# A change to a kernel

A Trainium2 kernel in Tile. Each change is traced through the code before it is run; then its result is given, and at the end why.

## The reference

~~~python
import numpy as np
import jax
import jax.numpy as jnp
def _softmax(x, axis=-1):
    return jax.nn.softmax(x, axis=axis)
def _gelu(x):
    return jax.nn.gelu(x, approximate=True)
def _silu(x):
    return jax.nn.silu(x)
def _sigmoid(x):
    return jax.nn.sigmoid(x)
def _layernorm(x, axis=-1, eps=1e-05):
    m = jnp.mean(x, axis=axis, keepdims=True)
    v = jnp.var(x, axis=axis, keepdims=True)
    return (x - m) / jnp.sqrt(v + eps)
def _scatter_add(tgt, idx, src, axis=0):
    return tgt.at[idx].add(src)
def _segment_sum(src, seg, n):
    return jax.ops.segment_sum(src, seg, n)
kernel_name = 'mk_macaron_d1_jaxref_r4_72aa84'
def setup_inputs(seed: int=0):
    np.random.seed(seed)
    _w = jnp.asarray
    def _L0_attn_setup():
        import jax, jax.numpy as jnp
        import numpy as np
        B, S, D = (2, 512, 512)
        N_HEADS, N_KV_HEADS = (16, 4)
        HEAD_DIM = D // N_HEADS
        def _apply_rope(xh, positions):
            Dh = xh.shape[-1]
            half = Dh // 2
            freqs = 1.0 / 10000.0 ** (jnp.arange(half, dtype=jnp.float32) / half)
            angles = positions[:, None].astype(jnp.float32) * freqs[None, :]
            cos, sin = (jnp.cos(angles), jnp.sin(angles))
            xp = xh.reshape(*xh.shape[:-1], half, 2)
            x0, x1 = (xp[..., 0], xp[..., 1])
            r0 = x0 * cos - x1 * sin
            r1 = x0 * sin + x1 * cos
            return jnp.stack([r0, r1], axis=-1).reshape(xh.shape)
        key = jax.random.key(seed)
        ks = jax.random.split(key, 5)
        x = jax.random.normal(ks[0], (B, S, D), dtype=jnp.float32)
        W_q = jax.random.normal(ks[1], (D, D), dtype=jnp.float32) * 0.02
        W_k = jax.random.normal(ks[2], (D, N_KV_HEADS * HEAD_DIM), dtype=jnp.float32) * 0.02
        W_v = jax.random.normal(ks[3], (D, N_KV_HEADS * HEAD_DIM), dtype=jnp.float32) * 0.02
        W_o = jax.random.normal(ks[4], (D, D), dtype=jnp.float32) * 0.02
        return {'x': x, 'W_q': W_q, 'W_k': W_k, 'W_v': W_v, 'W_o': W_o}
    _L0_attn_in = _L0_attn_setup()
    def _L0_ffn_setup():
        import jax, jax.numpy as jnp
        import numpy as np
        def _sparsify_2to4(h):
            B, S, I = h.shape
            g = h.reshape(B, S, I // 4, 4)
            a = jnp.abs(g)
            _, idx = jax.lax.top_k(a, 2)
            pos = jnp.arange(4)
            mask = (pos == idx[..., 0:1]) | (pos == idx[..., 1:2])
            return (g * mask.astype(g.dtype)).reshape(B, S, I)
        key = jax.random.key(seed)
        k1, k2, k3, k4 = jax.random.split(key, 4)
        B, S, H, I = (4, 512, 512, 2048)
        x = jax.random.normal(k1, (B, S, H), dtype=jnp.float32)
        w_gate = jax.random.normal(k2, (H, I), dtype=jnp.float32) / np.sqrt(H)
        w_up = jax.random.normal(k3, (H, I), dtype=jnp.float32) / np.sqrt(H)
        w_down = jax.random.normal(k4, (I, H), dtype=jnp.float32) / np.sqrt(I)
        return {'x': x, 'w_gate': w_gate, 'w_up': w_up, 'w_down': w_down}
    _L0_ffn_in = _L0_ffn_setup()
    _d = {'L0_attn_x': _L0_attn_in['x'], 'L0_attn_W_q': _L0_attn_in['W_q'], 'L0_attn_W_k': _L0_attn_in['W_k'], 'L0_attn_W_v': _L0_attn_in['W_v'], 'L0_attn_W_o': _L0_attn_in['W_o'], 'L0_ffn_w_gate': _L0_ffn_in['w_gate'], 'L0_ffn_w_up': _L0_ffn_in['w_up'], 'L0_ffn_w_down': _L0_ffn_in['w_down']}
    _x0 = _d['L0_attn_x']
    _d['L0_attn_x'] = jax.random.normal(jax.random.fold_in(jax.random.key(seed), 1), (8, 512, 512), dtype=_x0.dtype)
    del _x0
    return _d
def reference(L0_attn_x, L0_attn_W_q, L0_attn_W_k, L0_attn_W_v, L0_attn_W_o, L0_ffn_w_gate, L0_ffn_w_up, L0_ffn_w_down):
    def _L0_attn_ref(x, W_q, W_k, W_v, W_o):
        import jax, jax.numpy as jnp
        import numpy as np
        B, S, D = (2, 512, 512)
        N_HEADS, N_KV_HEADS = (16, 4)
        HEAD_DIM = D // N_HEADS
        def _apply_rope(xh, positions):
            Dh = xh.shape[-1]
            half = Dh // 2
            freqs = 1.0 / 10000.0 ** (jnp.arange(half, dtype=jnp.float32) / half)
            angles = positions[:, None].astype(jnp.float32) * freqs[None, :]
            cos, sin = (jnp.cos(angles), jnp.sin(angles))
            xp = xh.reshape(*xh.shape[:-1], half, 2)
            x0, x1 = (xp[..., 0], xp[..., 1])
            r0 = x0 * cos - x1 * sin
            r1 = x0 * sin + x1 * cos
            return jnp.stack([r0, r1], axis=-1).reshape(xh.shape)
        b, s, d = x.shape
        positions = jnp.arange(s)
        rep = N_HEADS // N_KV_HEADS
        Q = (x @ W_q).reshape(b, s, N_HEADS, HEAD_DIM).transpose(0, 2, 1, 3)
        K = (x @ W_k).reshape(b, s, N_KV_HEADS, HEAD_DIM).transpose(0, 2, 1, 3)
        V = (x @ W_v).reshape(b, s, N_KV_HEADS, HEAD_DIM).transpose(0, 2, 1, 3)
        Qr = _apply_rope(Q, positions)
        K_rep = jnp.tile(K, (1, rep, 1, 1))
        V_rep = jnp.tile(V, (1, rep, 1, 1))
        Kr = _apply_rope(K_rep, positions)
        scores = jnp.einsum('bhqd,bhkd->bhqk', Qr, Kr) / HEAD_DIM ** 0.5
        weights = jax.nn.softmax(scores, axis=-1)
        out = jnp.einsum('bhqk,bhkd->bhqd', weights, V_rep)
        out = out.transpose(0, 2, 1, 3).reshape(b, s, d)
        return out @ W_o
    def _L0_ffn_ref(x, w_gate, w_up, w_down):
        import jax, jax.numpy as jnp
        import numpy as np
        def _sparsify_2to4(h):
            B, S, I = h.shape
            g = h.reshape(B, S, I // 4, 4)
            a = jnp.abs(g)
            _, idx = jax.lax.top_k(a, 2)
            pos = jnp.arange(4)
            mask = (pos == idx[..., 0:1]) | (pos == idx[..., 1:2])
            return (g * mask.astype(g.dtype)).reshape(B, S, I)
        h = jax.nn.silu(jnp.einsum('bsh,hi->bsi', x, w_gate)) * jnp.einsum('bsh,hi->bsi', x, w_up)
        h_sparse = _sparsify_2to4(h)
        return jnp.einsum('bsi,ih->bsh', h_sparse, w_down)
    x = L0_attn_x
    x = x + 0.5 * _L0_ffn_ref(_layernorm(x, axis=-1), L0_ffn_w_gate, L0_ffn_w_up, L0_ffn_w_down)
    x = x + _L0_attn_ref(_layernorm(x, axis=-1), L0_attn_W_q, L0_attn_W_k, L0_attn_W_v, L0_attn_W_o)
    x = x + 0.5 * _L0_ffn_ref(_layernorm(x, axis=-1), L0_ffn_w_gate, L0_ffn_w_up, L0_ffn_w_down)
    return x
_drawn_inputs = setup_inputs
def setup_inputs(seed=0):
    import zlib
    import numpy as np
    out = dict(_drawn_inputs(seed))
    spreads = {}
    factors = {'L0_attn_W_q': 8.0, 'L0_attn_W_k': 8.0, 'L0_attn_W_v': 5.002, 'L0_attn_W_o': 5.093}
    for name, (base, spread) in spreads.items():
        noise = np.random.default_rng([zlib.crc32(name.encode()), seed]).standard_normal(out[name].shape)
        drawn = base * np.exp(spread * noise) if base else spread * noise
        out[name] = jnp.asarray(drawn.astype(out[name].dtype))
    for name, factor in factors.items():
        out[name] = (out[name] * factor).astype(out[name].dtype)
    return out
~~~

## The kernel

This version passes the check below. Parts that the changes do not touch are left out, as marked.

~~~python
import math
from collections import deque
from contextlib import ExitStack
from functools import partial
import concourse.bass as bass
import concourse.tile as tile
from concourse import mybir
from concourse._compat import with_exitstack
from concourse.masks import make_identity
FP = mybir.dt.float32
BF = mybir.dt.bfloat16
AF = mybir.ActivationFunctionType
ALU = mybir.AluOpType
AX = mybir.AxisListType
PSUM = bass.MemoryType.PSUM
P = 128
N_HEADS, N_KV, HD = 16, 4, 32
EPS = 1e-5
SWAP = [i ^ 1 for i in range(32)]
QUARTERS = 16
@with_exitstack
def macaron_block(
# ... lines 23 to 33 left out
):
    nc = tc.nc
    B, S, D = x.shape
    ND = D // P
    NT = S // P
    NCH = w_gu.shape[0]
    KV = N_KV * HD
    HALF = S // 2
    const = ctx.enter_context(tc.tile_pool(name="const", bufs=1))
    dram = ctx.enter_context(tc.tile_pool(name="dram", bufs=1, space=bass.MemoryType.DRAM))
    xp = ctx.enter_context(tc.tile_pool(name="xp", bufs=1))
    xtp = ctx.enter_context(tc.tile_pool(name="xtp", bufs=2))
    hp = ctx.enter_context(tc.tile_pool(name="hp", bufs=3))
    ep = ctx.enter_context(tc.tile_pool(name="ep", bufs=2))
    tp = ctx.enter_context(tc.tile_pool(name="tp", bufs=2))
    wgp = ctx.enter_context(tc.tile_pool(name="wgp", bufs=QUARTERS))
    cp = ctx.enter_context(tc.tile_pool(name="cp", bufs=2))
    wdp = ctx.enter_context(tc.tile_pool(name="wdp", bufs=3))
    sp = ctx.enter_context(tc.tile_pool(name="sp", bufs=1))
    wap = ctx.enter_context(tc.tile_pool(name="wap", bufs=1))
    qkvp = ctx.enter_context(tc.tile_pool(name="qkvp", bufs=1))
    pp = ctx.enter_context(tc.tile_pool(name="pp", bufs=2))
    xnp = ctx.enter_context(tc.tile_pool(name="xnp", bufs=4))
    work = ctx.enter_context(tc.tile_pool(name="work", bufs=2))
    small = ctx.enter_context(tc.tile_pool(name="small", bufs=3))
    ps_mm = ctx.enter_context(tc.tile_pool(name="ps_mm", bufs=1, space=PSUM))
    ps_sc = ctx.enter_context(tc.tile_pool(name="ps_sc", bufs=1, space=PSUM))
    ps_acc = ctx.enter_context(tc.tile_pool(name="ps_acc", bufs=1, space=PSUM))
    ctx.enter_context(tc.manual_schedule())
    tokens = []
    for b in range(B):
        between = [dram.tile([S, D], FP, name=f"x{i}_{b}") for i in (1, 2)]
        tokens.append([x[b], *between, out[b]])
    def load_x(b, i):
        xb = xp.tile([P, NT, D], FP, tag="x", name="x")
        for t in range(NT):
            nc.sync.dma_start(out=xb[:, t, :], in_=tokens[b][i][t * P : (t + 1) * P, :])
        return xb
    Q11, Q12, Q22, Q21, S1, S2, S3, S4 = range(8)
    gu_sums = [dram.tile([P, 4, 2, ND // 2, P], FP, name=f"gu_{i}") for i in range(2 * NCH)]
# ... lines 74 to 78 left out
    for block in blocks:
        for i in range(2 * NCH):
            if block == blocks[0]:
                order = Q11, Q12, Q21, Q22, S1, S2, S3, S4
            elif block == blocks[-1] and i >= 2 * NCH - 2:
                order = Q11, Q12, Q21, Q22
            else:
                order = Q11, S1, S2, S4, S3, Q12, Q22
            coming.extend((block, i, q) for q in order)
    quarters = {}
    def load_quarters(*used):
        for key in used:
            del quarters[key]
        while coming and len(quarters) < QUARTERS:
            block, i, q = key = coming.popleft()
            quarters[key] = w = wgp.tile([P, 2, ND // 2, P], FP, tag="w", name="w")
            if q <= Q21:
                nc.sync.dma_start(out=w, in_=w_gu[i // 2, i % 2][:, q])
            elif block != blocks[0]:
                nc.sync.dma_start(out=w, in_=gu_sums[i][:, q - S1])
    xs = {(0, 0): load_x(0, 0)}
    load_quarters()
    ident = const.tile([P, P], FP, name="ident")
    make_identity(nc, ident)
    minus_half = const.tile([P, 1], FP, name="minus_half")
    nc.vector.memset(minus_half, -0.5)
    ones = const.tile([P, P], BF, name="ones")
    nc.vector.memset(ones, 1.0)
    ones32 = const.tile([P, HD], FP, name="ones32")
    nc.vector.memset(ones32, 1.0)
    dummy = const.tile([P, 2], FP, name="dummy")
    nc.vector.memset(dummy, 0.0)
    z = const.tile([P, NT, N_KV, HD], BF, name="z")
    nc.vector.memset(z, 0.0)
    identb = const.tile([P, P], BF, name="identb")
    HEARD, TOLD = 0.2, 0.15
    at = {"pe": 0.0, "dve": 0.0, "act": 0.0}
    urgent, put_off, for_later = deque(), deque(), deque()
    def takes(engine, us, ready=0.0):
        at[engine] = max(at[engine], ready) + us
        return at[engine]
    def pe_heard():
        return at["pe"] + HEARD
    class Later:
        def __init__(self, us, does, ready, queue):
            self.us, self.does, self.ready, self.queue, self.end = us, does, ready, queue, None
        def run(self):
            assert self.queue.popleft() is self
            self.does()
            self.end = takes("dve", self.us, self.ready)
        def fits(self, slack):
            return max(at["dve"], self.ready) + self.us <= at["pe"] + slack
    def later(us, does, ready=None, queue=put_off):
        queue.append(Later(us, does, pe_heard() if ready is None else ready, queue))
        return queue[-1]
    def soon(us, does, ready=None):
        return later(us, does, ready, urgent)
    def ensure(entries):
        for entry in entries:
            while entry.end is None:
                entry.queue[0].run()
        return max((entry.end for entry in entries), default=0.0)
    def when(entries):
        return max((math.inf if entry.end is None else entry.end for entry in entries), default=0.0)
    class Slots:
        def __init__(self, pool, tag, bufs):
            self.pool, self.tag, self.uses = pool, tag, deque([[] for _ in range(bufs)])
        def tile(self, shape, dtype, name):
            self.ready = ensure(self.uses.popleft())
            self.uses.append([])
            return self.pool.tile(shape, dtype, tag=self.tag, name=name)
        def used(self, entry, back=0):
            self.uses[-1 - back].append(entry)
            return entry
    p_slots = Slots(pp, "p", 2)
    w_slots = Slots(work, "w", 2)
    row_slots = Slots(cp, "row", 2)
    corner_slots = Slots(cp, "corner", 2)
    wa_slots = Slots(wap, "wa", 1)
    sc_slots = Slots(ps_sc, "sc", 1)
    acc_slots = Slots(ps_acc, "acc", 1)
    banks = deque([i, [], 0.0] for i in range(3))
    class Bank:
        def __init__(self, shape, name, dtype=FP):
            self.slot = banks.popleft()
            takes("pe", 0.0, max(self.slot[2], ensure(self.slot[1])) + TOLD)
            self.slot[1:] = [], 0.0
            self.tile = ps_mm.tile(shape, dtype, tag=f"mm{self.slot[0]}", name=name)
        def free(self, entries=(), end=0.0):
            self.slot[1:] = list(entries), end
            banks.append(self.slot)
    def copied(dst, src):
        act, dve = max(at["act"], pe_heard()) + 0.6, max(at["dve"], pe_heard()) + 0.62
        if act < dve + 0.2:
            nc.scalar.copy(dst, src)
            return takes("act", 0.6, pe_heard())
        nc.vector.tensor_copy(dst, src)
        return takes("dve", 0.62, pe_heard())
    def function(f):
        nc.scalar.activation(dummy[:, 1:2], dummy[:, 0:1], f)
        takes("act", 1.4)
    def transposed(parts):
        kind = parts[0].dtype
        tr = Bank([P, 4, P], "tr", kind)
        for c, part in enumerate(parts):
            nc.tensor.transpose(tr.tile[:, c, :], part, ident if kind == FP else identb)
        takes("pe", 0.65 if kind == FP else 0.45)
        return tr
    def now():
        return 0.0
    in_xT = []
    def layernorm_t(got, tag, src=None, xb=None):
        xn = []
        for t in range(NT):
            xn.append(xnp.tile([P, D], FP, tag=tag, name="xn"))
            if xb is None:
                nc.sync.dma_start(out=xn[t], in_=src[t * P : (t + 1) * P, :])
        mv = small.tile([P, NT, 2], FP, tag="mv", name="mv")
        rs = small.tile([P, 4, NT], FP, tag="rs", name="rs")
        def moments(t):
            st = small.tile([P, 6], FP, tag="st", name="st")
            nc.vector.bn_stats(out=st, in_=xn[t] if xb is None else xb[:, t, :])
            nc.vector.bn_aggr(out=mv[:, t, :], in_=st)
        def scales(ts):
            at = slice(ts[0], ts[-1] + 1)
            va, r0, q, nb = (rs[:, i, at] for i in range(4))
            nc.gpsimd.tensor_scalar(va, mv[:, at, 1], EPS, None, ALU.add)
            nc.gpsimd.tensor_tensor(r0, va, minus_half.to_broadcast([P, len(ts)]), ALU.pow)
            for _ in range(2):
                nc.gpsimd.tensor_tensor(q, r0, r0, ALU.mult)
                nc.gpsimd.tensor_tensor(q, q, va, ALU.mult)
                nc.gpsimd.tensor_scalar(q, q, -0.5, 1.5, ALU.mult, ALU.add)
                nc.gpsimd.tensor_tensor(r0, r0, q, ALU.mult)
            nc.gpsimd.tensor_tensor(nb, mv[:, at, 0], r0, ALU.mult)
            nc.gpsimd.tensor_scalar(nb, nb, -1.0, None, ALU.mult)
        def normalise(t):
            nc.scalar.activation(xn[t], xn[t], AF.Identity, bias=rs[:, 3, t : t + 1], scale=rs[:, 1, t : t + 1])
            takes("act", 0.82)
        def turn(t):
            if t == 0:
                assert len(in_xT) < 2
                in_xT.append(got)
                got["xT"] = xtp.tile([P, ND, S], FP, tag="xT", name="xT")
            xT = got["xT"]
            tr = transposed([xn[t][:, c * P : (c + 1) * P] for c in range(ND)])
            nc.scalar.copy(xT[:, :, t * P : (t + 1) * P], tr.tile)
            tr.free(end=takes("act", 0.6, pe_heard()))
        def sums():
            xT = got["xT"]
            (b11, b12), (b21, b22) = ([xT[:, 2 * i : 2 * i + 2, j * HALF : (j + 1) * HALF] for j in range(2)] for i in range(2))
            got["sums"] = ts = tp.tile([P, 4, 2, HALF], FP, tag="ts", name="ts")
            got["made"] = [
                later(0.62, partial(nc.vector.tensor_tensor, ts[:, i], a, b, ALU.subtract), at["act"])
                for i, a, b in ((0, b12, b11), (1, b22, ts[:, 0]), (2, b22, b12), (3, b21, ts[:, 1]))
            ]
        if xb is None:
# ... lines 235 to 246 left out
            for t in range(NT):
                normalise(t)
                end = at["act"]
                yield now if t < NT - 1 else lambda: end if len(in_xT) < 2 else None
            for t in range(NT):
                turn(t)
                yield now
            if tag == "xf":
                sums()
        else:
            function(AF.Sqrt)
            for t in range(NT + 1):
                if t < NT:
                    moments(t)
                    va = rs[:, 0, t : t + 1]
                    nc.vector.tensor_scalar(va, mv[:, t, 1:2], EPS, None, ALU.add)
                    nc.scalar.activation(va, va, AF.Sqrt)
                if t:
                    i = t - 1
                    nc.vector.reciprocal(rs[:, 1, i : i + 1], rs[:, 0, i : i + 1])
                    nc.vector.tensor_scalar(
                        xn[i], xb[:, i, :], mv[:, i, 0:1], rs[:, 1, i : i + 1], ALU.subtract, ALU.mult
                    )
                    turn(i)
            function(AF.Silu)
            sums()
    def fill(slack=HEARD):
        while True:
            steps = thin["next"]
            for queue in (urgent, put_off, for_later):
                if queue and queue[0].fits(slack):
                    queue[0].run()
                    break
            else:
                if not steps or max(at["dve"], steps[1]) + steps[0] > at["pe"] + slack:
                    return
                step()
    thin = {"steps": iter(()), "next": None, "halves": 2}
    def keep_two_of_four(h, made, sums=None, halves=(0, 1)):
        thin["halves"] = halves[0]
        def magnitudes(half):
            a = sp.tile([P, 4, HALF], FP, tag="a", name="a")
            nc.scalar.activation(a, h[:, :, half * HALF : (half + 1) * HALF], AF.Abs)
            takes("act", 1.06, at["dve"])
            return a
        yield 0.0, at["pe"] + 2.0
        ensure(made)
        a = magnitudes(halves[0])
        for half in halves:
            hh = h[:, :, half * HALF : (half + 1) * HALF]
            yield 0.7, at["act"]
            m = sp.tile([P, 8, HALF], BF, tag="m", name="m")
            g01, g23, g02, g13, g03, g12, s0, s1 = (m[:, i, :] for i in range(8))
            nc.vector.tensor_tensor(m[:, 0:2, :], a[:, 0:4:2, :], a[:, 1:4:2, :], ALU.is_ge)
            yield 0.72, 0.0
            nc.vector.tensor_tensor(m[:, 2:4, :], a[:, 0:2, :], a[:, 2:4, :], ALU.is_ge)
            yield 0.7, 0.0
            nc.vector.tensor_tensor(g03, a[:, 0, :], a[:, 3, :], ALU.is_ge)
            nc.vector.tensor_tensor(g12, a[:, 1, :], a[:, 2, :], ALU.is_ge)
            if half != halves[-1]:
                a = magnitudes(half + 1)
            yield 0.4, 0.0
            nc.vector.tensor_tensor(s0, g01, g02, ALU.add)
            nc.vector.tensor_tensor(s1, g12, g13, ALU.add)
            yield 0.4, 0.0
            nc.vector.tensor_tensor(s0, s0, g03, ALU.add)
            nc.vector.tensor_tensor(s1, s1, g01, ALU.subtract)
            yield 0.4, 0.0
            nc.vector.tensor_tensor(g02, g02, g12, ALU.add)
            nc.vector.tensor_tensor(g03, g03, g13, ALU.add)
            yield 0.4, 0.0
            nc.vector.tensor_tensor(g02, g23, g02, ALU.subtract)
            nc.vector.tensor_tensor(g03, g03, g23, ALU.add)
            for r, (s, op, n) in enumerate(
                ((s0, ALU.is_ge, 2.0), (s1, ALU.is_ge, 1.0), (g02, ALU.is_ge, 0.0), (g03, ALU.is_le, 1.0))
            ):
                yield 0.36, 0.0
                nc.vector.scalar_tensor_tensor(hh[:, r, :], s, n, hh[:, r, :], op, ALU.mult)
            if sums is not None:
                (h11, h21), (h12, h22) = ([h[:, i::2, :HALF], h[:, i::2, HALF:]] for i in range(2))
                if half == 0:
                    nc.gpsimd.tensor_tensor(sums[:, 2], h11, h12, ALU.add)
                else:
                    nc.gpsimd.tensor_tensor(sums[:, 1], h21, h22, ALU.add)
                    nc.gpsimd.tensor_tensor(sums[:, 0], h11, h22, ALU.add)
                    nc.gpsimd.tensor_tensor(h12, h12, h22, ALU.subtract)
                    nc.gpsimd.tensor_tensor(h21, h21, h11, ALU.subtract)
            thin["halves"] = half + 1
    def step():
        us, ready = thin["next"]
        thin["next"] = next(thin["steps"], None)
        takes("dve", us, ready)
    def need(halves):
        while thin["halves"] < halves and thin["next"]:
            step()
    def begin(steps):
        while thin["next"]:
            step()
        thin["steps"] = steps
        thin["next"] = next(steps)
    gu_made, written = {}, {}
    owed = []
    HD2 = D // 2
    PRODUCTS = (
# ... lines 351 to 358 left out
    SUMS = ("11+22", "12-22", "21-11", "11+12", "21+22")
    combined = {
        (g, name): dram.tile([P, 4, HD2], FP, name=f"wd_{g}_{i}")
# ... lines 362 to 364 left out
    def combine_down():
        for c in range(NCH):
            raw = p_slots.tile([P, 4, D], FP, "raw")
# ... lines 368 to 372 left out
            sums = wa_slots.tile([P, 6, 2, HD2], FP, "sums")
            def combine(i, name, c=c, quarter=quarter, sums=sums):
                op = ALU.add if name[2] == "+" else ALU.subtract
                nc.vector.tensor_tensor(sums[:, i], quarter[name[:2]], quarter[name[3:]], op)
                nc.sync.dma_start(out=combined[c // 2, name][:, c % 2 * 2 : c % 2 * 2 + 2, :], in_=sums[:, i])
# ... lines 378 to 382 left out
    def down_weights(g, name):
        w = wdp.tile([P, 4, HD2], FP, tag="wd", name="wd")
        if (g, name) in combined:
            nc.sync.dma_start(out=w, in_=combined[g, name])
        else:
            i = int(name[0]) - 1
            for q in range(2):
                nc.sync.dma_start(
                    out=w[:, 2 * q : 2 * q + 2, :], in_=w_down[2 * g + q][:, i::2, i * HD2 : (i + 1) * HD2]
                )
        return w
    def ffn(b, final, last):
# ... lines 395 to 397 left out
        def store(xb, ts):
            for t in ts:
                nc.sync.dma_start(out=done[t * P : (t + 1) * P, :], in_=xb[:, t, :])
        def products(hs, g):
            operands = []
            def load():
                if len(operands) < len(PRODUCTS):
                    operands.append(down_weights(g, PRODUCTS[len(operands)][1]))
            def product(i):
                name, _, quarters = PRODUCTS[i]
                y = Bank([P, 2, HD2], "y")
                for t in range(2):
                    for n in range(4):
                        h, e = hs[n // 2]
                        if name in ("11+22", "21+22", "11+12"):
                            part = e[:, ("11+22", "21+22", "11+12").index(name), n % 2, :]
                        else:
                            row, col = int(name[0]) - 1, int(name[1]) - 1
                            part = h[:, 2 * (n % 2) + col, row * HALF : (row + 1) * HALF]
                        nc.tensor.matmul(
                            out=y.tile[:, t, :],
                            lhsT=part[:, t * P : (t + 1) * P],
                            rhs=operands[i][:, n, :],
                            start=(n == 0),
                            stop=(n == 3),
                        )
                takes("pe", 3.69)
                load()
                xb = xs[b, final]
                def add(half, side, sign, ends):
                    to = xb[:, 2 * half : 2 * half + 2, side * HD2 : (side + 1) * HD2]
                    nc.vector.scalar_tensor_tensor(to, y.tile, 0.5 * sign, to, ALU.mult, ALU.add)
                    if ends and g == NCH // 2 - 1 and i >= 5:
                        store(xb, (0, 1) if i == 5 else (2, 3))
                fill()
                y.free([soon(0.62, partial(add, *to, to == quarters[-1])) for to in quarters])
                written[b, final] = y.slot[1]
            for _ in range(3):
                load()
            return [(1 if i < 2 else 2, partial(product, i)) for i in range(len(PRODUCTS))]
        def down(h, w, c, t):
            xb = xs[b, final]
            y = Bank([P, D], "y")
            for r in range(4):
                nc.tensor.matmul(
                    out=y.tile, lhsT=h[:, r, t * P : (t + 1) * P], rhs=w[:, r, :], start=(r == 0), stop=(r == 3)
                )
            takes("pe", 3.62)
            fill()
            nc.vector.scalar_tensor_tensor(xb[:, t, :], y.tile, 0.5, xb[:, t, :], ALU.mult, ALU.add)
            y.free(end=takes("dve", 0.62, pe_heard()))
            if c == NCH - 1:
                store(xb, (t,))
        def hidden(h, i, r, cols):
            n = cols.stop - cols.start
            for m in range(2):
                ps = Bank([P, n], "gu")
                for k in range(ND):
                    w = quarters[(b, final), i, ((Q11, Q12), (Q21, Q22))[r % 2][k // 2]]
                    nc.tensor.matmul(
                        out=ps.tile, lhsT=w[:, m, k % 2, :], rhs=xT[:, k, cols], start=(k == 0), stop=(k == ND - 1)
                    )
                takes("pe", 3.62 * n / S)
                fill()
                if m == 0:
                    nc.scalar.activation(h[:, r, cols], ps.tile, AF.Silu)
                    ps.free(end=takes("act", 0.6, pe_heard()))
                else:
                    nc.vector.tensor_tensor(h[:, r, cols], h[:, r, cols], ps.tile, ALU.mult)
                    ps.free(end=takes("dve", 0.62, max(pe_heard(), at["act"])))
                yield n / S
        def woven(h, i, r, last_one):
            ts = normed[b, final]["sums"]
            b11, b21, b22 = xT[:, 0:2, :HALF], xT[:, 2:4, :HALF], xT[:, 2:4, HALF:]
            def product(bank, q, rhs, first, ready=0.0):
                lhs = quarters[(b, final), i, q]
                takes("pe", 0.0, ready + TOLD)
                for m in range(2):
                    for k in range(2):
                        nc.tensor.matmul(
                            out=bank.tile[:, m, :],
                            lhsT=lhs[:, m, k, :],
                            rhs=rhs[:, k, :],
                            start=(first and m == 0 and k == 0),
                            stop=(k == 1),
                            skip_group_check=True,
                        )
                takes("pe", 1.83)
                if not opens:
                    load_quarters(((b, final), i, q))
                fill()
            def add(to, bank, ready):
                nc.vector.tensor_tensor(to, bank.tile, to, ALU.add)
                return takes("dve", 0.62, max(pe_heard(), ready))
            row = row_slots.tile([P, 2, S], FP, "row")
            corner = corner_slots.tile([P, 2, HALF], FP, "corner")
            left, right = row[:, :, :HALF], row[:, :, HALF:]
            x = Bank([P, 2, HALF], "x")
            product(x, Q11, b11, True)
            end = copied(left, x.tile)
            yield 0.5
            takes("pe", 0.0, ensure(normed[b, final].pop("made", ())) + TOLD)
            v = Bank([P, 2, HALF], "v")
            product(v, S1, ts[:, 0], True, ensure(gu_made.pop(i, ())))
            at_corner = copied(corner, v.tile)
            yield 0.5
            product(x, S2, ts[:, 1], False, end)
            end = at_right = copied(right, x.tile)
            yield 0.5
            product(v, S4, b22, False, at_corner)
            v.free(end=add(right, v, at_right))
            yield 0.5
            product(x, S3, ts[:, 2], False, end)
            end = add(corner, x, at_corner)
            nc.scalar.activation(h[:, r + 1, HALF:], corner[:, 0, :], AF.Silu)
            takes("act", 0.4, end)
            multiply = partial(nc.vector.tensor_tensor, h[:, r + 1, HALF:], h[:, r + 1, HALF:], corner[:, 1, :], ALU.mult)
            corner_slots.used(later(0.36, multiply, at["act"]))
            yield 0.5
            z = Bank([P, 2, HALF], "z")
            product(z, Q12, b21, True)
            at_left = add(left, z, 0.0)
            z.free(end=at_left)
            yield 0.5
            product(x, Q22, ts[:, 3], False, end)
            nc.scalar.activation(h[:, r + 1, :HALF], x.tile[:, 0, :], AF.Silu)
            takes("act", 0.38, pe_heard())
            multiply = partial(nc.vector.tensor_tensor, h[:, r + 1, :HALF], h[:, r + 1, :HALF], x.tile[:, 1, :], ALU.mult)
            last_one[:] = [soon(0.36, multiply, at["act"])]
            x.free(last_one)
            nc.scalar.activation(h[:, r, :], row[:, 0, :], AF.Silu)
            takes("act", 0.62, at_left)
            multiply = partial(nc.vector.tensor_tensor, h[:, r, :], h[:, r, :], row[:, 1, :], ALU.mult)
            last_one += [row_slots.used(later(0.65, multiply, at["act"]))]
            yield 0.5
        def combine_gu(i):
            w = [quarters[(b, final), i, q] for q in range(8)]
            def one(j, a, b, op):
                nc.vector.tensor_tensor(w[j], a, b, op)
                nc.sync.dma_start(out=gu_sums[i][:, j - S1], in_=w[j])
            gu_made[i] = [
                later(0.62, partial(one, j, w[a], w[b], op), at["pe"], for_later)
                for j, a, b, op in (
                    (S1, Q21, Q22, ALU.add),
                    (S2, S1, Q11, ALU.subtract),
                    (S3, Q11, Q21, ALU.subtract),
                    (S4, Q12, S2, ALU.subtract),
                )
            ]
        opens = (b, final) == blocks[0]
        hs, last_one = [], []
        for c in range(NCH):
            plain = last and c >= NCH - 2
            h = hp.tile([P, 4, S], FP, tag="h", name="h")
            if plain:
                w_plain = p_slots.tile([P, 4, D], FP, "w_plain")
                nc.sync.dma_start(out=w_plain, in_=w_down[c])
                e = None
            else:
                e = ep.tile([P, 3, 2, HALF], FP, tag="e", name="e")
            def some(n, needed=True):
                for halves, y in owed[:n]:
                    if needed:
                        need(halves)
                    y()
                    yield 1
                del owed[:n]
# ... lines 565 to 603 left out
    def attention(b):
        ensure(written[b, 0])
        wa = wa_slots.tile([P, ND, D + 2 * KV], FP, "wqkv")
# ... lines 607 to 610 left out
        cs = p_slots.tile([P, 4, S], FP, "cs")
# ... lines 612 to 615 left out
        qT = qkvp.tile([P, ND, S], FP, tag="qT", name="qT")
        kT = qkvp.tile([P, S], FP, tag="kT", name="kT")
        v = qkvp.tile([P, NT, KV], FP, tag="v", name="v")
        def projected(dst, col, scale):
# ... lines 620 to 626 left out
            sw = w_slots.tile([P, S], FP, "sw")
# ... lines 628 to 656 left out
        vps.free(end=takes("act", 0.6, pe_heard()))
        wo = wa_slots.tile([P, ND, D + 2 * KV], FP, "wo")
        nc.sync.dma_start(out=wo[:, :, :D], in_=w_o.rearrange("(c p) n -> p c n", p=P))
        yield partial(when, of_k + of_q[0])
        def scores(c, t, nm):
            sc = sc_slots.tile([P, N_KV, S], FP, "sc")
            for kv, rows in enumerate(heads):
                nc.tensor.matmul(
                    out=sc[:, kv, :], lhsT=qT[rows, c, t * P : (t + 1) * P], rhs=kT[rows, :], start=True, stop=True
                )
            takes("pe", 1.15)
            for kv in range(N_KV):
                one = partial(nc.vector.tensor_reduce, nm[:, t, kv : kv + 1], sc[:, kv, :], AX.X, ALU.max, negate=True)
                found = soon(0.6, one)
            return [sc_slots.used(found)]
        def in_pieces(nm):
            def pieces():
                nc.vector.tensor_copy(z[:, :, :, 0], nm)
                for i in (1, 2):
                    nc.vector.tensor_tensor(nm, nm, z[:, :, :, i - 1], ALU.subtract)
                    nc.vector.tensor_copy(z[:, :, :, i], nm)
            return [soon(1.15, pieces)]
        def pieces_by_row():
            tr = transposed([z[:, t, :, :].rearrange("p h d -> p (h d)") for t in range(NT)])
            mT = small.tile([P, S], BF, tag="mT", name="mT", bufs=1)
            nc.scalar.copy(mT, tr.tile.rearrange("p t q -> p (t q)"))
            tr.free(end=takes("act", 0.6, pe_heard()))
            return mT
        def exponentials(c, t, mT):
            st = sc_slots.tile([P, N_KV, S], FP, "st")
            p = p_slots.tile([P, N_KV, S], FP, "p")
# ... lines 688 to 691 left out
            for kv in range(N_KV):
                rows = slice(kv * HD, kv * HD + 3)
                nc.tensor.matmul(out=st[:, kv, :], lhsT=ones[rows, :], rhs=mT[rows, :], start=False, stop=True)
            takes("pe", 1.45)
            function(AF.Exp)
            nc.scalar.activation(p, st, AF.Exp)
            end = takes("act", 1.88, max(pe_heard(), p_slots.ready + 0.1))
            function(AF.Silu)
            return p, end
        def weighted(t, ops, p):
            for kv, rows in enumerate(heads):
                nc.tensor.matmul(
                    out=ops[rows, :], lhsT=v[:, t, rows], rhs=p[:, kv, :], start=(t == 0), stop=(t == NT - 1)
                )
            takes("pe", 1.1)
        def summed(p, before):
            if before is None:
                return []
            for kv in range(N_KV):
                made = later(0.6, partial(nc.vector.tensor_tensor, p[:, kv], p[:, kv], before[:, kv], ALU.add))
            return [p_slots.used(p_slots.used(made), 1)]
        def divided(c, ops, p, sums):
            ensure(sums)
            den = Bank([P, S], "den")
            for kv, rows in enumerate(heads):
                nc.tensor.matmul(out=den.tile[rows, :], lhsT=ones32, rhs=p[:, kv, :], start=True, stop=True)
            takes("pe", 1.6)
            rT = w_slots.tile([P, S], FP, "rT")
            nc.scalar.activation(rT, den.tile, AF.Ln)
            den.free(end=takes("act", 1.9, pe_heard()))
            nc.scalar.activation(rT, rT, AF.Exp, scale=-1.0)
            takes("act", 1.95)
            function(AF.Silu)
            made = later(0.65, partial(nc.vector.tensor_tensor, qT[:, c, :], ops, rT, ALU.mult), at["act"])
            return [acc_slots.used(w_slots.used(made))]
        def maxima():
            return small.tile([P, NT, N_KV], FP, tag="nm", name="nm")
        nm = maxima()
        ensure(of_k + of_q[0])
        for t in range(NT):
            found = scores(0, t, nm)
            yield partial(when, found)
        pieces = in_pieces(nm)
        yield partial(when, pieces)
        last, end = None, 0.0
        for c in range(ND):
            ensure(pieces)
            mT = pieces_by_row()
            turned = at["act"]
            nm = maxima()
            p = before = None
            found, sums = [], []
            for t in range(NT):
                if t:
                    if t == 1:
                        ops = acc_slots.tile([P, S], FP, "ops")
                    weighted(t - 1, ops, p)
                if c + 1 < ND:
                    found = scores(c + 1, t, nm)
                if t:
                    sums = summed(p, before)
                elif last is not None:
                    out_of = divided(*last)
                yield partial(lambda f, turned: max(when(f), turned), found, turned)
# ... lines 756 to 759 left out
            if c + 1 < ND:
                pieces = in_pieces(nm)
            last = (c, ops, p, summed(p, before))
            yield partial(when, pieces + last[3])
        xts = []
        for t in range(NT):
            xts.append(xnp.tile([P, D], FP, tag="xa", name="xt"))
            nc.sync.dma_start(out=xts[t], in_=tokens[b][1][t * P : (t + 1) * P, :])
        out_of = divided(*last)
        yield partial(when, out_of)
        ensure(out_of)
        for t, xt in enumerate(xts):
            y = Bank([P, D], "y")
            for k in range(ND):
                nc.tensor.matmul(
                    out=y.tile, lhsT=qT[:, k, t * P : (t + 1) * P], rhs=wo[:, k, :D], start=(k == 0), stop=(k == ND - 1)
                )
            takes("pe", 3.65)
            fill()
            def add(t=t, xt=xt, y=y):
                nc.vector.tensor_tensor(xt, y.tile, xt, ALU.add)
                nc.sync.dma_start(out=tokens[b][2][t * P : (t + 1) * P, :], in_=xt)
            made = [soon(0.62, add)]
            y.free(made)
            if t == NT - 1:
                ensure(made)
            yield now
    normed = {(b, i): {} for b in range(B) for i in range(2)}
    WIDTH = 7 * NCH + 7 * NCH // 2
    NORM = 5 + 2 * NT
    ATTENTION = NORM + ND + 2 + NT + 1 + ND * (2 * NT + 1) + 1 + NT
    def place(b, i):
        return WIDTH * blocks.index((b, i))
    sides = [(9, 25, 3 * NCH, combine_down, None, None)]
    for b, i in blocks[1:]:
        stage = partial(layernorm_t, normed[b, i], "xf", tokens[b][2 * i])
        sides.append((place(b, i) - 15, place(b, i) - 2, NORM, stage, ("attention", b) if i else None, None))
    before = 0
    for b in range(B):
        left = place(B - 1, 1) - 13 - before
        first = max(before, place(b, 0) + WIDTH + 16)
        if first % WIDTH > 17:
            first += WIDTH - first % WIDTH
        last = min(place(b, 1) - 13, max(before + left / (B - b), first + 1.4 * WIDTH))
        assert last - first > ATTENTION * 0.8
        sides.append((first, last, ATTENTION, partial(attention, b), ("attention", b - 1) if b else None, ("attention", b)))
        before = last
    sides.sort(key=lambda s: s[0])
    for _ in layernorm_t(normed[0, 0], "xf", xb=xs[0, 0]):
        pass
    nc.scalar.copy(identb, ident)
    LATE = 3.0
    n, running, past = 6.5, [], {None}
    def start():
        for side in list(sides):
            first, last, steps, stage, needs, name = side
            if first <= n and needs in past:
                sides.remove(side)
                pace = (last - first) / steps
                running.append({"due": first, "pace": pace, "left": steps, "stage": stage(), "ready": now})
                running[-1]["name"] = name
    def go_on(side):
        side["left"] -= 1
        side["due"] += side["pace"]
        side["ready"] = next(side["stage"])
        fill()
        if not side["left"]:
            assert next(side["stage"], None) is None
            running.remove(side)
            past.add(side["name"])
    for b, i in blocks:
        while "sums" not in normed[b, i]:
            start()
            go_on(next(side for side in running if side["ready"]() is not None))
        for groups in ffn(b, i, (b, i) == blocks[-1]):
            n += groups
            start()
            for side in list(running):
                ready = side["ready"]()
                if n > side["due"] and ready is not None and (ready + TOLD <= at["pe"] or n > side["due"] + LATE):
                    go_on(side)
    for halves, y in owed:
        need(halves)
        y()
    assert not put_off and not urgent and not for_later
def _rope_tables(seq):
    import numpy as np
    half = HD // 2
    freqs = np.float32(1.0) / np.float32(10000.0) ** (np.arange(half, dtype=np.float32) / np.float32(half))
    angles = np.arange(seq, dtype=np.float32)[None, :] * np.repeat(freqs, 2)[:, None]
    sign = np.where(np.arange(HD) % 2 == 0, np.float32(-1), np.float32(1))[:, None]
    tables = np.stack([np.cos(angles), sign * np.sin(angles)])
    return np.ascontiguousarray(np.tile(tables, (1, P // HD, 1)).astype(np.float32))
def kernel(**inputs):
# ... lines 854 to 856 left out
    def given(name):
        return np.asarray(inputs[name])
    x = given("L0_attn_x")
    B, S, D = x.shape
    def by_groups(w):
        w = w.reshape(2, D // (2 * P), P, w.shape[1] // (4 * P), P, 2, 2)
        return w.transpose(3, 5, 6, 0, 2, 1, 4)
# ... lines 864 to 878 left out
    for name, a in laid_out.items():
        a = np.ascontiguousarray(a)
        arrays[f"in_{name}"] = a
        args.append(nc.dram_tensor(f"in_{name}", a.shape, mybir.dt.from_np(a.dtype), kind="ExternalInput").ap())
    args.append(nc.dram_tensor("out_0", (B, S, D), FP, kind="ExternalOutput").ap())
# ... lines 884 to 888 left out
~~~

## The check

Each version is built for the chip and then run in the instruction-level simulator with its race detector on. The run must end, and the outputs must be finite and agree with the reference within bounds. A version can fail by a data race, a semaphore race, a deadlock, NaN or inf, wrong values, a read of memory that it has not written, or a refusal by the build. The simulator fills memory that was never written with NaN and refuses most reads of bytes that still belong to an earlier tile. Tile gives a tile its slot at its first write; tiles of one tag take their slots in the order in which the code first writes them, while other ready work may be reordered; a deadlock over slots is found when the kernel is built.

## Change 1, to the kernel above

~~~diff
--- before.py
+++ after.py
@@ -174,9 +174,12 @@
             return takes("act", 0.6, pe_heard())
         nc.vector.tensor_copy(dst, src)
         return takes("dve", 0.62, pe_heard())
+    table = [None]
     def function(f):
-        nc.scalar.activation(dummy[:, 1:2], dummy[:, 0:1], f)
-        takes("act", 1.4)
+        if table[0] != f:
+            table[0] = f
+            nc.scalar.activation(dummy[:, 1:2], dummy[:, 0:1], f)
+            takes("act", 1.4)
     def transposed(parts):
         kind = parts[0].dtype
         tr = Bank([P, 4, P], "tr", kind)
@@ -278,23 +281,26 @@
                     queue[0].run()
                     break
             else:
-                if not steps or max(at["dve"], steps[1]) + steps[0] > at["pe"] + slack:
+                if not steps:
+                    return
+                ready = steps[1] if isinstance(steps[1], float) else steps[1]()
+                if max(at["dve"], ready) + steps[0] > at["pe"] + slack:
                     return
                 step()
     thin = {"steps": iter(()), "next": None, "halves": 2}
     def keep_two_of_four(h, made, sums=None, halves=(0, 1)):
         thin["halves"] = halves[0]
-        def magnitudes(half):
+        def magnitudes(half, ready):
             a = sp.tile([P, 4, HALF], FP, tag="a", name="a")
             nc.scalar.activation(a, h[:, :, half * HALF : (half + 1) * HALF], AF.Abs)
-            takes("act", 1.06, at["dve"])
+            takes("act", 1.06, ready)
             return a
-        yield 0.0, at["pe"] + 2.0
+        yield 0.0, lambda: when(made)
         ensure(made)
-        a = magnitudes(halves[0])
+        a = magnitudes(halves[0], ensure(made) + TOLD)
         for half in halves:
             hh = h[:, :, half * HALF : (half + 1) * HALF]
-            yield 0.7, at["act"]
+            yield 0.7, at["act"] + HEARD
             m = sp.tile([P, 8, HALF], BF, tag="m", name="m")
             g01, g23, g02, g13, g03, g12, s0, s1 = (m[:, i, :] for i in range(8))
             nc.vector.tensor_tensor(m[:, 0:2, :], a[:, 0:4:2, :], a[:, 1:4:2, :], ALU.is_ge)
@@ -303,14 +309,15 @@
             yield 0.7, 0.0
             nc.vector.tensor_tensor(g03, a[:, 0, :], a[:, 3, :], ALU.is_ge)
             nc.vector.tensor_tensor(g12, a[:, 1, :], a[:, 2, :], ALU.is_ge)
-            if half != halves[-1]:
-                a = magnitudes(half + 1)
+            taken = at["dve"]
             yield 0.4, 0.0
             nc.vector.tensor_tensor(s0, g01, g02, ALU.add)
             nc.vector.tensor_tensor(s1, g12, g13, ALU.add)
             yield 0.4, 0.0
             nc.vector.tensor_tensor(s0, s0, g03, ALU.add)
             nc.vector.tensor_tensor(s1, s1, g01, ALU.subtract)
+            if half != halves[-1]:
+                a = magnitudes(half + 1, taken + TOLD)
             yield 0.4, 0.0
             nc.vector.tensor_tensor(g02, g02, g12, ALU.add)
             nc.vector.tensor_tensor(g03, g03, g13, ALU.add)
@@ -334,8 +341,8 @@
             thin["halves"] = half + 1
     def step():
         us, ready = thin["next"]
+        takes("dve", us, ready if isinstance(ready, float) else 0.0)
         thin["next"] = next(thin["steps"], None)
-        takes("dve", us, ready)
     def need(halves):
         while thin["halves"] < halves and thin["next"]:
             step()
@@ -460,6 +467,7 @@
                 takes("pe", 3.62 * n / S)
                 fill()
                 if m == 0:
+                    function(AF.Silu)
                     nc.scalar.activation(h[:, r, cols], ps.tile, AF.Silu)
                     ps.free(end=takes("act", 0.6, pe_heard()))
                 else:
@@ -509,26 +517,29 @@
             yield 0.5
             product(x, S3, ts[:, 2], False, end)
             end = add(corner, x, at_corner)
-            nc.scalar.activation(h[:, r + 1, HALF:], corner[:, 0, :], AF.Silu)
-            takes("act", 0.4, end)
-            multiply = partial(nc.vector.tensor_tensor, h[:, r + 1, HALF:], h[:, r + 1, HALF:], corner[:, 1, :], ALU.mult)
-            corner_slots.used(later(0.36, multiply, at["act"]))
             yield 0.5
+            if i % 2 == 0 or at["act"] < at["pe"]:
+                function(AF.Silu)
             z = Bank([P, 2, HALF], "z")
             product(z, Q12, b21, True)
             at_left = add(left, z, 0.0)
             z.free(end=at_left)
             yield 0.5
             product(x, Q22, ts[:, 3], False, end)
+            function(AF.Silu)
             nc.scalar.activation(h[:, r + 1, :HALF], x.tile[:, 0, :], AF.Silu)
             takes("act", 0.38, pe_heard())
             multiply = partial(nc.vector.tensor_tensor, h[:, r + 1, :HALF], h[:, r + 1, :HALF], x.tile[:, 1, :], ALU.mult)
-            last_one[:] = [soon(0.36, multiply, at["act"])]
+            last_one[:] = [soon(0.36, multiply, at["act"] + HEARD)]
             x.free(last_one)
             nc.scalar.activation(h[:, r, :], row[:, 0, :], AF.Silu)
             takes("act", 0.62, at_left)
             multiply = partial(nc.vector.tensor_tensor, h[:, r, :], h[:, r, :], row[:, 1, :], ALU.mult)
-            last_one += [row_slots.used(later(0.65, multiply, at["act"]))]
+            last_one += [row_slots.used(later(0.65, multiply, at["act"] + HEARD))]
+            nc.scalar.activation(h[:, r + 1, HALF:], corner[:, 0, :], AF.Silu)
+            takes("act", 0.4, end)
+            multiply = partial(nc.vector.tensor_tensor, h[:, r + 1, HALF:], h[:, r + 1, HALF:], corner[:, 1, :], ALU.mult)
+            last_one += [corner_slots.used(later(0.36, multiply, at["act"] + HEARD))]
             yield 0.5
         def combine_gu(i):
             w = [quarters[(b, final), i, q] for q in range(8)]
@@ -696,7 +707,6 @@
             function(AF.Exp)
             nc.scalar.activation(p, st, AF.Exp)
             end = takes("act", 1.88, max(pe_heard(), p_slots.ready + 0.1))
-            function(AF.Silu)
             return p, end
         def weighted(t, ops, p):
             for kv, rows in enumerate(heads):
@@ -717,11 +727,12 @@
                 nc.tensor.matmul(out=den.tile[rows, :], lhsT=ones32, rhs=p[:, kv, :], start=True, stop=True)
             takes("pe", 1.6)
             rT = w_slots.tile([P, S], FP, "rT")
+            function(AF.Ln)
             nc.scalar.activation(rT, den.tile, AF.Ln)
-            den.free(end=takes("act", 1.9, pe_heard()))
+            den.free(end=takes("act", 0.6, pe_heard()))
+            function(AF.Exp)
             nc.scalar.activation(rT, rT, AF.Exp, scale=-1.0)
-            takes("act", 1.95)
-            function(AF.Silu)
+            takes("act", 0.65)
             made = later(0.65, partial(nc.vector.tensor_tensor, qT[:, c, :], ops, rT, ALU.mult), at["act"])
             return [acc_slots.used(w_slots.used(made))]
         def maxima():
@@ -787,6 +798,7 @@
     normed = {(b, i): {} for b in range(B) for i in range(2)}
     WIDTH = 7 * NCH + 7 * NCH // 2
     NORM = 5 + 2 * NT
+    WEIGHTS = [0.5] * (NORM + ND + 2) + [0.7] * (NT + 1) + [0.9] * (ND * (2 * NT + 1) + 1) + [0.5] * NT
     ATTENTION = NORM + ND + 2 + NT + 1 + ND * (2 * NT + 1) + 1 + NT
     def place(b, i):
         return WIDTH * blocks.index((b, i))
@@ -815,12 +827,13 @@
             first, last, steps, stage, needs, name = side
             if first <= n and needs in past:
                 sides.remove(side)
-                pace = (last - first) / steps
+                weights = WEIGHTS if steps == ATTENTION else [1.0] * steps
+                pace = [(last - first) / sum(weights) * w for w in weights]
                 running.append({"due": first, "pace": pace, "left": steps, "stage": stage(), "ready": now})
                 running[-1]["name"] = name
     def go_on(side):
         side["left"] -= 1
-        side["due"] += side["pace"]
+        side["due"] += side["pace"].pop(0)
         side["ready"] = next(side["stage"])
         fill()
         if not side["left"]:
~~~

### Trace

1. The hunks in order.
 - `function`: a host list `table`; the `dummy[:, 1:2]` activation is issued only when the table name differs.
 - `fill`: the ready entry of a step may be a callable.
 - `keep_two_of_four`: `magnitudes(half, ready)`; the first yield carries a lambda; the second `a` (pool `sp`, tag `a`, one slot) is filled two steps later.
 - `step`: `takes` moves ahead of `next`.
 - `hidden`: a `function(AF.Silu)` is added.
 - `woven`: the corner Silu and multiply (`h[:, r + 1, HALF:]`, `corner`) move to the last stage, `last_one` gains an entry, and two `function(AF.Silu)` calls are added.
 - `exponentials`: the trailing `function(AF.Silu)` goes.
 - `divided`: `function(AF.Ln)` and `function(AF.Exp)` are added, the final Silu goes, and time estimates shrink.
 - `WEIGHTS`, `start`, `go_on`: pace becomes a list, popped once per step.

2. `fill` and `step`. The yielded ready values are `lambda: when(made)`, `at["act"] + HEARD` and `0.0`. The last two are floats, since `at` starts at 0.0 and grows by floats. Can the lambda reach `takes`? The line `ready if isinstance(ready, float) else 0.0` stops it. `when` gives `math.inf` for an unrun entry, so `fill` returns without a step, while `need` and `begin` still force one through `step()`. The forced `next` then reaches `ensure(made)`, which issues the missing multiplies before the Abs reads `h`. An empty `made` gives 0.0, and the second `ensure(made)` only returns recorded ends. Closed.

3. The single slot of tag `a`. First trip, half 0: `a` is written by Abs and read by four `is_ge` instructions, the last being `a[:, 1, :], a[:, 2, :]`. The new Abs for half 1 is emitted two yields later, after the `s0`/`s1` updates, which touch only `m`. All readers of the old `a` therefore precede its replacement in program order, and the replacement precedes `m[:, 0:2, :]` of half 1. Could half 0 have overwritten the `h` that half 1 reads? The writes go to `hh`, columns 0 to HALF−1, while the Abs reads columns from HALF on, and the `sums` writes to `h12` come only in half 1. With `halves` of one element no second Abs exists. Closed by `if half != halves[-1]`.

4. `woven`, the moved corner. `corner` is written by `copied(corner, v.tile)`, then by `add(corner, x, at_corner)` after S3, and now read in the last stage by `corner[:, 0, :]` and `corner[:, 1, :]`. Does anything rewrite it in between? The Q12 stage adds into `left`, and the Q22 product writes bank `x` only. `end` is set at S3 and not reassigned before `takes("act", 0.4, end)`.
 The slot: `corner_slots.used` appends to `uses[-1]`, as `row_slots.used` does in the same stage, so the multiply is registered for this tile. Two slots exist, and the second next `corner_slots.tile` pops this use and runs the multiply first.

5. Completeness of `h`. `last_one[:]` is set to the `soon` entry, `x.free(last_one)` copies it with `list(entries)`, and then the row and corner entries are appended. For two woven pairs of one chunk, the second pair resets the list; the first pair's row and corner multiplies sit earlier in `put_off`, and `ensure` pops from the front until the second pair's corner entry has run. The urgent queue works likewise. Before the change the corner multiply preceded the row one in the queue; now it follows and is itself listed, so nothing is dropped and the closing `assert not put_off` has no new leftover from here. The call that hands `last_one` to `keep_two_of_four` is left out, so the claim rests on the FIFO.

6. Banks. `x` is read by the Silu of `x.tile[:, 0, :]` and the `soon` multiply of `x.tile[:, 1, :]`, and `x.free` holds that entry. `v` and `z` are freed as before. `den.free(end=...)` changes only an estimated time; the read of `den.tile` by the Ln activation is already emitted when the bank is queued again.

7. Pacing. With NT = 4, ND = 4 and NORM = 5 + 8 = 13, the four WEIGHTS parts have 19, 5, 37 and 4 entries, 65 in all. ATTENTION = 13 + 4 + 2 + 4 + 1 + 36 + 1 + 4 = 65. `pace.pop(0)` runs once per decrement of `left`, so the list empties at the same trip. Sides of 13 or 3·NCH = 12 steps (NCH = 4) take `[1.0] * steps`. The sum of a side's paces is still `last - first`. Closed by the equal counts.

8. `function` and missing tables. Dropping a dummy activation could leave a wrong table only if nothing loaded one. The Trainium skill, in ScalarE: Activation LUTs, states that a compiler pass puts a load before every activation that needs one. The real activations keep their own function arguments, so the skipped dummies alter no value.

9. `function` and its operand. The added calls pass new functions through `nc.scalar.activation(dummy[:, 1:2], dummy[:, 0:1], f)`. Which value is fed? `nc.vector.memset(dummy, 0.0)` fills both columns, and later calls write only column 1, so column 0 stays 0.0. Per function: Sqrt(0) = 0, Silu(0) = 0, Exp(0) = 1, all finite. Ln is new here: before the change, Ln ran only on `den.tile`, a sum of exponentials. Now `function(AF.Ln)` computes ln(1·0 + 0), which is minus infinity, in 128 partitions of `dummy[:, 1:2]`.

10. Is that call reached? `divided` runs for every `c` of every `b`, eight batches with ND = 4. The table name beforehand is Exp from `exponentials` or Silu from the ffn, and Ln is replaced by Exp three lines on, so `table[0] != f` holds on the first call and on each later one. No schedule avoids it. Does the infinity spread? `dummy[:, 1:2]` is never an input of any printed instruction, so the output would stay finite. The event is an inf produced on the way, not one in `out`.

11. Other operands in `divided`: `rT` is written by Ln of a positive sum, then by Exp with scale −1 in place on the same queue, and multiplied later through `later`. That is unchanged in value.

12. Weighing. The queue, slot, bank and pacing changes close by steps 2 to 7. The one certain fault on every schedule is the Ln of a zeroed dummy, giving minus infinity in the first `divided`. Whether the simulator's finiteness test covers a scratch column that nobody reads is the remaining doubt. The forecast is that a non-finite value is reported at that activation.

Verdict before the run: it produces NaN or inf (chance of passing: 24 in 100).

### Result

The version produced NaN or inf.

~~~text
NonfiniteError: dt.float32@dummy_180_set:[[2, 128], [1, 1]]_acted has 128 nonfinite elements, 100%
~~~

## Trying a fix

Steps 9 and 10 found it: `function(AF.Ln)` on the zeroed column 0 of `dummy`. The message's 128 nonfinite elements, 100%, are the one written column `dummy[:, 1:2]` over 128 partitions of a row of 2. One repair is to supply an input that is finite under every function used.

~~~diff
--- before.py
+++ after.py
@@ -108,5 +108,5 @@
     nc.vector.memset(ones32, 1.0)
     dummy = const.tile([P, 2], FP, name="dummy")
-    nc.vector.memset(dummy, 0.0)
+    nc.vector.memset(dummy, 1.0)
     z = const.tile([P, NT, N_KV, HD], BF, name="z")
     nc.vector.memset(z, 0.0)
~~~

With 1.0 in column 0, Ln gives 0, Exp about 2.718, Sqrt 1 and Silu about 0.73, so every printed call of `function` writes a finite value. No printed instruction reads column 1, so no output value moves, and no tile or instruction is added. The remaining risk is a fault later in the run that the early stop hid, such as in the moved corner multiply; steps 3 to 7 find those orders sound. Chance of passing: 91 in 100.

The patched version passed the check.

The run confirms that with 1.0 in column 0 of `dummy` no check objects any more, so the early stop hid no second fault that the check finds; the patched version was not run on a chip. The patch cures the fault, since Ln now gets 1.0 in place of 0.0, gives 0, and no infinity is made. It gives up no overlap and no part of the change.

## Why change 1 failed

The rule that decides is seen in the message: the simulator refuses a nonfinite activation result even where nothing reads it. Before the change the printed calls passed only Sqrt, Silu and Exp to `function`, all finite at 0.

By the printed code only the checker objects: column 1 of `dummy` is never an input of a printed instruction, so no output would change on a chip.

The trace in hindsight. The forecast before the first run was right, and by the real cause. Steps 9 and 10 decided it, and both hold. The result settles the doubt left in step 12: the finiteness test does cover a scratch column that nobody reads. Step 5 rested partly on the left-out call that hands over `last_one`, as it stated; the patched version passed with the moved corner multiply, the `sp` slot order and the weighted pacing in place, so the run shows no fault in them, though none was tested alone.

To carry over. When a change passes a new function to a dummy activation that exists only to bring in a table, evaluate that function at the constant the dummy holds, since this simulator refuses a nonfinite activation result even in a column that nothing reads.
